# A change to a kernel

A Trainium2 kernel in raw Bass. Each change is traced through the code before it is run; then its result is given, and at the end why.

## The inputs

The reference program's inputs, by name, type and shape:

~~~text
r_dense_features: float32 [2048, 128]
ids: int32 [2048, 26]
tbl_0: float32 [12500, 128]
tbl_1: float32 [1000, 128]
tbl_2: float32 [12500, 128]
tbl_3: float32 [1000, 128]
tbl_4: float32 [125000, 128]
tbl_5: float32 [1000, 128]
tbl_6: float32 [1000, 128]
tbl_7: float32 [1000, 128]
tbl_8: float32 [1000, 128]
tbl_9: float32 [1000, 128]
tbl_10: float32 [12500, 128]
tbl_11: float32 [1000, 128]
tbl_12: float32 [12500, 128]
tbl_13: float32 [1000, 128]
tbl_14: float32 [12500, 128]
tbl_15: float32 [1250, 128]
tbl_16: float32 [1250, 128]
tbl_17: float32 [12500, 128]
tbl_18: float32 [1250, 128]
tbl_19: float32 [1000, 128]
tbl_20: float32 [12500, 128]
tbl_21: float32 [1000, 128]
tbl_22: float32 [12500, 128]
tbl_23: float32 [1250, 128]
tbl_24: float32 [12500, 128]
tbl_25: float32 [1000, 128]
W_top1: float32 [607, 512]
b_top1: float32 [512]
W_top2: float32 [512, 256]
b_top2: float32 [256]
W_top3: float32 [256, 1]
~~~

## The kernel

This version passes the check below. Lines that stand in the diff are not repeated here, as marked.

~~~python
from contextlib import ExitStack
import concourse.bass as bass
from concourse import mybir
F32 = mybir.dt.float32
F32R = mybir.dt.float32r
I32 = mybir.dt.int32
ALU = mybir.AluOpType
ACT = mybir.ActivationFunctionType
P = 128
QUAD = 32
PER = P // QUAD
TILES = 2
BANK = 512
NUM_TABLES = 26
SELECTED = [3, 5, 7, 9, 11, 13, 6, 8]
def runs(features):
    out, i = [], 0
    while i < len(features):
        step = features[i + 1] - features[i] if i + 1 < len(features) else 1
        n = 1
        while i + n < len(features) and features[i + n] - features[i + n - 1] == step:
            n += 1
        out.append((i, features[i], step, n))
        i += n
    return out
def dlrm_kernel(nc: bass.Bass, dense, ids, selected_ids, tables, W1, b1, W2, b2, W3, out):
    B, D = dense.shape
    NT = len(tables)
    F = NT + 1
    H1, H2 = W1.shape[1], W2.shape[1]
    PAIRS = F * (F - 1) // 2
    MACRO = TILES * P
    NM = B // MACRO
    KC = next(k for k in range(1, 9) if PAIRS % k == 0 and PAIRS // k <= P)
    KP = PAIRS // KC
# ... lines 36 to 67 stand in the diff
    Q_H1 = Q_CHUNK + KC
    Q_H2 = Q_H1 + N1
    Q_Y = Q_H2 + N2
    T_USES = Q_Y + 1
    assert T_USES % 2 == 0
    with ExitStack() as ctx:
        def sb(name, shape, dt=F32):
            return ctx.enter_context(nc.sbuf_tensor(name, shape, dt))
        def ps(name, shape):
            return ctx.enter_context(nc.psum_tensor(name, shape, F32))
        def sem(name):
            return ctx.enter_context(nc.semaphore(name))
        ident = sb("ident", [P, P])
        ids_sb = sb("ids_sb", [P, B // P, NT], I32)
        idx = [sb(f"idx{t}", [P, NT], I32) for t in range(TILES)]
        rows = [sb(f"rows{t}", [P, len(gathered_features), D]) for t in range(TILES)]
        x = [sb(f"x{t}", [D, P, QUAD]) for t in range(TILES)]
        dense_new = sb("dense_new", [D, PER, GROUPS])
# ... lines 86 to 111 stand in the diff
        hot = [sb(f"hot{i}", [VK, VC, MACRO], F32R) for i in range(HOTS)]
        picked = sb("picked", [D, NS, MACRO])
        x_ps = [ps(f"x_ps{i}", [P, 4, P]) for i in range(2)]
        gram_ps = [ps(f"gram_ps{i}", [P, UNIT_BANKS, BANK]) for i in range(2)]
        tail_ps = [ps(f"tail_ps{i}", [P, BANK]) for i in range(2)]
        ids_loaded = sem("ids_loaded")
        dense_loaded = [sem(f"dense_loaded{t}") for t in range(TILES)]
        weights_loaded = sem("weights_loaded")
        raw_loaded = [sem(f"raw_loaded{i}") for i in range(RAWS)]
        hi_ready = sem("hi_ready")
        lo_ready = sem("lo_ready")
        ids_all_loaded = [sem(f"ids_all_loaded{h}") for h in range(2)]
        iota_ready = sem("iota_ready")
        rows_ready = sem("rows_ready")
        ident_ready = sem("ident_ready")
        pads_ready = sem("pads_ready")
        w_summed = sem("w_summed")
        w_hi_ready = [sem("w_hi_ready_act"), sem("w_hi_ready_dve")]
# ... lines 130 to 136 stand in the diff
        joined = [sem(f"joined{t}") for t in range(TILES)]
        dense_hi_kept = sem("dense_hi_kept")
        dense_kept = sem("dense_kept")
        pairs_hi_moved = sem("pairs_hi_moved")
        h1_moved = sem("h1_moved")
        h1_split = sem("h1_split")
        gram_filled = sem("gram_filled")
        gram_moved = [sem("gram_moved_act"), sem("gram_moved_dve")]
        tail_begun = sem("tail_begun")
        tail_filled = sem("tail_filled")
        tail_moved = [sem(f"tail_moved{i}") for i in range(2)]
        stored = sem("stored")
        def wait(eng, s, value):
            if not isinstance(value, int) or value > 0:
                eng.wait_ge(s, value)
        block = ctx.enter_context(nc.Block())
        @block.sync
        def _(sp):
# ... lines 155 to 190 stand in the diff
            sp.wait_ge(stored, 16)
        @block.gpsimd
        def _(pool):
            def gather(m, t):
                tile = m * TILES + t
                pool.tensor_copy(idx[t][:], ids_sb[:, tile, :]).then_inc(idx_ready, 1)
# ... lines 197 to 203 stand in the diff
                                out=rows[t][:, i, :], out_offset=None, in_=tables[f - 1],
                                in_offset=bass.IndirectOffsetOnAxis(ap=idx[t][:, f - 1:f], axis=0),
                            ).then_inc(gathered[t][g], 16)
                        i += 1
            pool.iota(row_i[:], pattern=[[1, VC]], base=0, channel_multiplier=VC).then_inc(iota_ready, 1)
            pool.memset(ident[:], 0.0).then_inc(ident_ready, 1)
            pool.wait_ge(ident_ready, 1)
            pool.affine_select(out=ident[:], in_=ident[:], compare_op=ALU.not_equal, fill=1.0, base=0,
                               pattern=[[-1, P]], channel_multiplier=1).then_inc(ident_ready, 1)
            pool.wait_ge(ids_loaded, 16)
            for t in range(TILES):
# ... lines 215 to 221 stand in the diff
            def x_bank(m, k):
# ... lines 223 to 244 stand in the diff
                    for part in (table_hi, table_lo):
                        last = pe.matmul(bank, part[j][:, c, :], hot[j % HOTS][:, c, :],
# ... lines 247 to 285 stand in the diff
                        last = pe.transpose(bank[0:KP, s * GROUPS:(s + 1) * GROUPS],
                                            pairs[:, s, c * KP:(c + 1) * KP], ident[0:GROUPS, 0:GROUPS])
                    last.then_inc(tail_filled, 1)
            def product(bank, operands):
                steps = [(w[a], v[b]) for w, v in operands for a, b in ((0, 0), (0, 1), (1, 0))]
# ... lines 291 to 312 stand in the diff
                for s in range(PER):
                    for c in range(N2):
                        last = pe.matmul(bank[0:GROUPS, s:s + 1], h2[:, c, s * GROUPS:(s + 1) * GROUPS],
# ... lines 316 to 368 stand in the diff
                rows_s = slice(QUAD * s, QUAD * (s + 1))
                src = gram_ps[k % 2][rows_s, :, 0:PER_BANK * SW]
                src = src.rearrange("p b (i s f) -> p b i s f", s=PER, f=F)[:, :, :, s, :]
                dst = gram[rows_s, :, k * UNIT:(k + 1) * UNIT]
                last = copy(dst.rearrange("p f (b i) -> p b i f", b=UNIT_BANKS), src)
            return last
        def pair_columns(copy, q):
            for j, f0 in enumerate(pair_banks[q]):
                for i in range(2):
                    f = f0 + i
                    block_f = tail_ps[q % 2][i * GROUPS:(i + 1) * GROUPS, j * P:(j + 1) * P]
                    n = F - 1 - f
                    last = copy(pairs[:, :, first_pair[f]:first_pair[f] + n],
                                block_f.rearrange("p (s f) -> p s f", f=QUAD)[:, :, f + 1:F])
            return last
        @block.scalar
# ... lines 385 to 393 stand in the diff
                        copy(dense_new[:, :, t * QUAD:(t + 1) * QUAD],
                             x_ps[k % 2][:, 0, :].rearrange("p (g s) -> p s g", s=PER))
                    for i, f, step, n in runs(features):
# ... lines 397 to 405 stand in the diff
            def join(m, t):
                wait(act, gram_filled, (m - 1) * (TILES * UNITS) + (t + 1) * UNITS)
                for i in range(2):
                    act.wait_ge(x_moved[i], x_base(m) // 2)
                for i, f, step, n in runs(selected_features):
# ... lines 411 to 510 stand in the diff
            def copy(dst, src):
                return dve.tensor_copy(dst, src)
            def low_part(lo, whole, hi):
                return dve.tensor_tensor(lo, whole, hi.bitcast(F32), ALU.subtract)
# ... lines 515 to 528 stand in the diff
                    if c % HALF == HALF - 1:
                        last.then_inc(hot_ready, 1)
            def keep_dense(m):
                dve.wait_ge(dense_hi_kept, m + 1)
                low_part(dense_t[1][:], dense_new[:], dense_t[0][:]).then_inc(dense_kept, 1)
# ... lines 534 to 617 stand in the diff
        + ["W_top1", "b_top1", "W_top2", "b_top2", "W_top3"])
def kernel(**inputs):
    import numpy as _np
    import concourse.bacc as _bacc
    from concourse import mybir as _mybir
    from concourse.bass_utils import run_bass_kernel_spmd as _run
    nc = _bacc.Bacc("TRN2", target_bir_lowering=False, num_devices=1)
    given = {name: _np.ascontiguousarray(inputs[name]) for name in _INS}
    given["selected_ids"] = _np.ascontiguousarray(given["ids"].T[SELECTED])
    arrays, aps = {}, {}
    for name, a in given.items():
        arrays[f"in_{name}_dram"] = a
        aps[name] = nc.dram_tensor(f"in_{name}_dram", a.shape, _mybir.dt.from_np(a.dtype), kind="ExternalInput").ap()
    batch = inputs["r_dense_features"].shape[0]
    out = nc.dram_tensor("out_0_dram", (batch, 1), _mybir.dt.float32, kind="ExternalOutput").ap()
    dlrm_kernel(nc, aps["r_dense_features"], aps["ids"], aps["selected_ids"],
                [aps[f"tbl_{f}"] for f in range(NUM_TABLES)],
                aps["W_top1"], aps["b_top1"], aps["W_top2"], aps["b_top2"], aps["W_top3"], out)
    r = _run(nc, [arrays], core_ids=[0])
    return r.results[0]["out_0_dram"]
~~~

## The check

Each version is built for the chip and then run in the instruction-level simulator with its race detector on. The run must end, and the outputs must be finite and agree with the reference within bounds. A version can fail by a data race, a semaphore race, a deadlock, NaN or inf, wrong values, a read of memory that it has not written, or a refusal by the build. The simulator fills memory that was never written with NaN and refuses most reads of bytes that still belong to an earlier tile.

## Change 1, to the kernel above

~~~diff
--- before.py
+++ after.py
@@ -36,32 +36,47 @@
     N1, N2 = H1 // P, H2 // P
     GROUPS = MACRO // PER
     first_pair = [f * F - f * (f + 1) // 2 for f in range(F)]
-    assert D == P and F <= QUAD and MACRO <= BANK
+    assert D == P and F <= QUAD and MACRO <= BANK and (N1, N2) == (4, 2)
     NS = len(SELECTED)
     SROWS = tables[SELECTED[0]].shape[0]
     VC = 8
     VK = SROWS // VC
     assert all(tables[f].shape[0] == SROWS for f in SELECTED) and VK * VC == SROWS and VK <= P
     HALF = VC // 2
+    ID_PARTS = [range(0, (NS + 1) // 2), range((NS + 1) // 2, NS)]
     HOTS = 2
     RAWS = P * QUAD // (VC * D)
-    assert (KC + 2) * H1 + N1 * H2 <= P * QUAD
     PARTS = ("hi", "lo")
     selected_features = [f + 1 for f in SELECTED]
     gathered_features = [f for f in range(F) if f not in selected_features]
-    feature_groups = [gathered_features[i:i + 4] for i in range(0, len(gathered_features), 4)]
-    NG = len(feature_groups)
     assert gathered_features[0] == 0
+    quads = [gathered_features[i:i + 4] for i in range(0, len(gathered_features), 4)]
+    if NS % 2:
+        feature_groups = [quads, quads[:-1] + [quads[-1][:2], quads[-1][2:]]]
+    else:
+        feature_groups = [quads, quads]
     UNIT_BANKS = 2
     PER_BANK = 4
     UNIT = UNIT_BANKS * PER_BANK
     UNITS = P // PER // UNIT
     SW = PER * F
-    EARLY = NS // 2
-    X_USES = TILES * NG + NS
-    assert NS % 2 == 0 and X_USES % 2 == 0
+    def x_order(ahead):
+        def group(t, g0, g1=None):
+            return [("rows", t, g) for g in range(len(feature_groups[t]))[g0:g1]]
+        def table(*js):
+            return [("table", j) for j in js if j < NS and ahead]
+        return (group(0, 0, 2) + table(0) + group(0, 2, 4) + table(1) + group(0, 4) + table(2)
+                + group(1, 0, 4) + table(3) + group(1, 4) + table(4, 5, 6, 7))
+    X_USES = len(x_order(True))
+    assert X_USES % 2 == 0
     def x_base(m):
         return m * X_USES + NS
+    def x_use(m, *step):
+        if isinstance(m, int) and m < 0:
+            return X_USES - NS + step[1]
+        return x_order(not isinstance(m, int) or m < NM - 1).index(step)
+    def x_last(m, t):
+        return x_use(m, "rows", t, len(feature_groups[t]) - 1)
     assert F % 2 == 1 and 2 * GROUPS == P
     pair_banks = [list(range(f, min(f + 8, F - 1), 2)) for f in range(0, F - 1, 8)]
     Q_CHUNK = len(pair_banks)
@@ -86,26 +101,27 @@
         dense_t = [sb(f"dense_t_{part}", [D, PER, GROUPS], F32R) for part in PARTS]
         gram = sb("gram", [P, F, GROUPS])
         pairs = sb("pairs", [GROUPS, PER, PAIRS])
-        pairs_t = [sb(f"pairs_t_{part}", [KP, KC, MACRO], F32R) for part in PARTS]
+        pairs_t = sb("pairs_t", [KP, 2, KC, MACRO], F32R)
         w1d = [sb(f"w1d_{part}", [P, H1], F32R) for part in PARTS]
         w1p = [sb(f"w1p_{part}", [KP, KC, H1], F32R) for part in PARTS]
         w2 = [sb(f"w2_{part}", [P, N1, H2], F32R) for part in PARTS]
         w3 = sb("w3", [P, N2])
         bias1 = sb("bias1", [P, N1])
         bias2 = sb("bias2", [P, N2])
-        h1_new = [sb(f"h1_new{i}", [P, MACRO]) for i in range(2)]
-        h1 = [sb(f"h1_{part}", [P, N1, MACRO], F32R) for part in PARTS]
+        h1_new = sb("h1_new", [P, 2, MACRO])
+        h1 = sb("h1", [P, 2, N1, MACRO], F32R)
         h2 = sb("h2", [P, N2, MACRO])
         y = sb("y", [GROUPS, NM, PER])
         table_hi = [sb(f"table_hi{j}", [VK, VC, D], F32R) for j in range(NS)]
         table_lo = [sb(f"table_lo{j}", [VK, VC, D], F32R) for j in range(NS)]
-        x_flat = [x[t][:].rearrange("d b f -> d (b f)") for t in range(TILES)]
-        table_raw = [x_flat[0][0:VK, i * VC * D:(i + 1) * VC * D].rearrange("k (c d) -> k c d", c=VC)
-                     for i in range(RAWS)]
-        w1p_raw = x_flat[1][0:KP, 0:KC * H1].rearrange("k (c n) -> k c n", c=KC)
-        w1a_raw = x_flat[1][:, KC * H1:(KC + 1) * H1]
-        w1b_raw = x_flat[1][:, (KC + 1) * H1:(KC + 2) * H1]
-        w2_raw = x_flat[1][:, (KC + 2) * H1:(KC + 2) * H1 + N1 * H2].rearrange("p (c n) -> p c n", c=N1)
+        x_flat = x[1][:].rearrange("d b f -> d (b f)")
+        RAW = VC * D
+        table_raw = [x_flat[0:VK, i * RAW:(i + 1) * RAW].rearrange("k (c d) -> k c d", c=VC) for i in range(RAWS)]
+        w2_raw = x_flat[:, 0:N1 * H2].rearrange("p (c n) -> p c n", c=N1)
+        w1p_raw = x_flat[0:KP, RAW:RAW + KC * H1].rearrange("k (c n) -> k c n", c=KC)
+        w1a_raw = h1_new[:].rearrange("p a b -> p (a b)")
+        w1b_raw = h2[:].rearrange("p c b -> p (c b)")
+        assert NS >= RAWS >= 3 and N1 * H2 <= RAW and KC * H1 <= 2 * RAW and 2 * MACRO == H1 == N2 * MACRO
         row_i = sb("row_i", [P, VC], I32)
         row_f = sb("row_f", [P, VC])
         ids_all = sb("ids_all", [P, NS, MACRO], I32)
@@ -130,7 +146,7 @@
         w_lo_ready = sem("w_lo_ready")
         idx_ready = sem("idx_ready")
         gathers_begun = sem("gathers_begun")
-        gathered = [[sem(f"gathered{t}_{g}") for g in range(NG)] for t in range(TILES)]
+        gathered = [[sem(f"gathered{t}_{g}") for g in range(len(feature_groups[t]))] for t in range(TILES)]
         hot_ready = sem("hot_ready")
         x_filled = sem("x_filled")
         x_moved = [sem(f"x_moved{i}") for i in range(2)]
@@ -155,36 +171,41 @@
             def load_dense(m, t):
                 sp.dma_start(rows[t][:, 0, :], dense[bass.ds((m * TILES + t) * P, P), :]).then_inc(dense_loaded[t], 16)
             def load_ids_all(m, h):
-                js = slice(h * NS // 2, (h + 1) * NS // 2)
+                js = slice(ID_PARTS[h][0], ID_PARTS[h][-1] + 1)
                 src = selected_ids[js, bass.ds(m * MACRO, MACRO)]
                 sp.dma_start(ids_all[:, js, :], src.partition_broadcast(P)).then_inc(ids_all_loaded[h], 16)
             sp.dma_start(ids_sb[:], ids.rearrange("(t p) f -> p t f", p=P)).then_inc(ids_loaded, 16)
+            load_ids_all(0, 0)
             for j in range(NS):
                 if j >= RAWS:
                     sp.wait_ge(hi_ready, j - RAWS + 1)
                     sp.wait_ge(lo_ready, j - RAWS + 1)
                 src = tables[SELECTED[j]].rearrange("(k c) d -> k c d", c=VC)
                 sp.dma_start(table_raw[j % RAWS], src).then_inc(raw_loaded[j % RAWS], 16)
-                if j < 2:
-                    load_ids_all(0, j)
-                elif j < 4:
-                    load_dense(0, j - 2)
+                if j == 0:
+                    load_ids_all(0, 1)
+                elif j <= TILES:
+                    load_dense(0, j - 1)
             sp.dma_start(w1a_raw, W1[0:D, :]).then_inc(weights_loaded, 16)
             sp.dma_start(w1b_raw, W1[D + PAIRS:, :]).then_inc(weights_loaded, 16)
-            sp.dma_start(w1p_raw, W1[D:D + PAIRS, :].rearrange("(c k) n -> k c n", k=KP)).then_inc(weights_loaded, 16)
-            sp.dma_start(w2_raw, W2.rearrange("(c p) n -> p c n", p=P)).then_inc(weights_loaded, 16)
             sp.dma_start(w3[:], W3.rearrange("(c p) o -> p (c o)", p=P),
                          allow_slow_non_contiguous=True).then_inc(weights_loaded, 16)
             sp.dma_start(bias1[:], b1.rearrange("(c p) -> p c", p=P),
                          allow_slow_non_contiguous=True).then_inc(weights_loaded, 16)
             sp.dma_start(bias2[:], b2.rearrange("(c p) -> p c", p=P),
                          allow_slow_non_contiguous=True).then_inc(weights_loaded, 16)
+            for n, (raw, src) in enumerate(((w2_raw, W2.rearrange("(c p) n -> p c n", p=P)),
+                                            (w1p_raw, W1[D:D + PAIRS, :].rearrange("(c k) n -> k c n", k=KP)))):
+                taken = max(j for j in range(NS) if j % RAWS in ((0,), (1, 2))[n]) + 1
+                sp.wait_ge(hi_ready, taken)
+                sp.wait_ge(lo_ready, taken)
+                sp.dma_start(raw, src).then_inc(weights_loaded, 16)
             with sp.Fori(1, NM) as m:
                 for h in range(2):
-                    sp.wait_ge(hot_ready, (m - 1) * (2 * NS) + NS * (h + 1))
+                    sp.wait_ge(hot_ready, (m - 1) * (2 * NS) + 2 * (ID_PARTS[h][-1] + 1))
                     load_ids_all(m, h)
                 for t in range(TILES):
-                    sp.wait_ge(x_filled, x_base(m - 1) + (t + 1) * NG + t * EARLY)
+                    sp.wait_ge(x_filled, x_base(m - 1) + x_last(m - 1, t) + 1)
                     load_dense(m, t)
             sp.wait_ge(tail_moved[Q_Y % 2], 1 + T_USES // 2 * NM)
             sp.dma_start(out.rearrange("(m g s) o -> g m (s o)", m=NM, s=PER), y[:]).then_inc(stored, 16)
@@ -197,7 +218,7 @@
                 pool.wait_ge(idx_ready, tile + 1)
                 pool.sem_inc(gathers_begun, 1)
                 i = 0
-                for g, features in enumerate(feature_groups):
+                for g, features in enumerate(feature_groups[t]):
                     for f in features:
                         if f > 0:
                             pool.indirect_dma_start(
@@ -215,7 +236,7 @@
                 gather(0, t)
             with pool.Fori(1, NM) as m:
                 for t in range(TILES):
-                    pool.wait_ge(x_filled, x_base(m - 1) + (t + 1) * NG + t * EARLY)
+                    pool.wait_ge(x_filled, x_base(m - 1) + x_last(m - 1, t) + 1)
                     gather(m, t)
         @block.tensor
         def _(pe):
@@ -223,22 +244,23 @@
                 n = x_base(m) // 2 + k // 2
                 wait(pe, x_moved[k % 2], n)
                 return x_ps[k % 2]
-            def transposes(m, t, k0):
-                i = 0
-                for g, features in enumerate(feature_groups):
+            def transposes(m, t, g0, g1):
+                for g in range(g0, g1):
+                    features = feature_groups[t][g]
                     pe.wait_ge(gathered[t][g], (m + 1) * 16 * sum(f > 0 for f in features))
                     if features[0] == 0:
                         pe.wait_ge(dense_loaded[t], (m + 1) * 16)
-                    bank = x_bank(m, k0 + g)
-                    for j in range(len(features)):
-                        last = pe.transpose(bank[:, j, :], rows[t][:, i, :], ident[:])
-                        i += 1
+                    bank = x_bank(m, x_use(m, "rows", t, g))
+                    for j, f in enumerate(features):
+                        last = pe.transpose(bank[:, j, :], rows[t][:, gathered_features.index(f), :], ident[:])
                     last.then_inc(x_filled, 1)
-            def select(m, j, k):
+            def select(m, j):
+                if j >= NS:
+                    return
                 if isinstance(m, int) and m < 0:
                     pe.wait_ge(hi_ready, j + 1)
                     pe.wait_ge(lo_ready, j + 1)
-                bank = x_bank(m, k)[:].rearrange("p a b -> p (a b)")[:, 0:MACRO]
+                bank = x_bank(m, x_use(m, "table", j))[:].rearrange("p a b -> p (a b)")[:, 0:MACRO]
                 for c in range(VC):
                     if c % HALF == 0:
                         pe.wait_ge(hot_ready, (m + 1) * (2 * NS) + (2 * j + c // HALF + 1))
@@ -247,39 +269,42 @@
                                          start=(c == 0 and part is table_hi),
                                          stop=(c == VC - 1 and part is table_lo))
                 last.then_inc(x_filled, 1)
-            def gram_products(m, t, u0, u1, k_end):
-                if u0 == 0:
+            def gram_products(m, t, u):
+                if u == 0:
+                    if isinstance(m, int) and m == 0:
+                        pe.wait_ge(pads_ready, t + 1)
                     for i in range(2):
-                        pe.wait_ge(x_moved[i], x_base(m) // 2 + (k_end + 1 - i) // 2)
+                        pe.wait_ge(x_moved[i], x_base(m) // 2 + (x_last(m, t) + 2 - i) // 2)
                     pe.wait_ge(joined[t], m + 1)
-                for u in range(u0, u1):
-                    k = t * UNITS + u
-                    for e in range(2):
-                        wait(pe, gram_moved[e], m * (TILES * UNITS) + (k - 1))
-                    for i in range(UNIT):
-                        a = PER * (u * UNIT + i)
-                        last = pe.matmul(
-                            gram_ps[k % 2][:, i // PER_BANK, (i % PER_BANK) * SW:(i % PER_BANK + 1) * SW],
-                            x[t][:, a:a + PER, :], x[t][:, a:a + PER, 0:F], start=True, stop=True)
-                    last.then_inc(gram_filled, 1)
+                k = t * UNITS + u
+                for e in range(2):
+                    wait(pe, gram_moved[e], m * (TILES * UNITS) + (k - 1))
+                for i in range(UNIT):
+                    a = PER * (u * UNIT + i)
+                    last = pe.matmul(
+                        gram_ps[k % 2][:, i // PER_BANK, (i % PER_BANK) * SW:(i % PER_BANK + 1) * SW],
+                        x[t][:, a:a + PER, :], x[t][:, a:a + PER, 0:F], start=True, stop=True)
+                last.then_inc(gram_filled, 1)
             def tail_bank(m, q):
                 pe.wait_ge(tail_moved[q % 2], m * (T_USES // 2) + (q // 2 + 1))
                 return tail_ps[q % 2]
             def tail_ready(m, q):
                 pe.wait_ge(tail_moved[0], m * (T_USES // 2) + ((q + 1) // 2 + 1))
                 pe.wait_ge(tail_moved[1], m * (T_USES // 2) + (q // 2 + 1))
-            def pair_transposes(m):
-                for e in range(2):
-                    pe.wait_ge(gram_moved[e], (m + 1) * (TILES * UNITS))
-                for q, features in enumerate(pair_banks):
+            def pair_transposes(m, q0, q1):
+                if q0 == 0:
+                    for e in range(2):
+                        pe.wait_ge(gram_moved[e], (m + 1) * (TILES * UNITS))
+                for q in range(q0, q1):
                     bank = tail_bank(m, q)
-                    for j, f in enumerate(features):
+                    for j, f in enumerate(pair_banks[q]):
                         last = pe.transpose(bank[:, j * P:(j + 1) * P],
                                             gram[:, f:f + 2, :].rearrange("p f g -> p (f g)"), ident[:])
                     last.then_inc(tail_filled, 1)
-            def chunk_transposes(m):
-                tail_ready(m, Q_CHUNK)
-                for c in range(KC):
+            def chunk_transposes(m, c0, c1):
+                if c0 == 0:
+                    tail_ready(m, Q_CHUNK)
+                for c in range(c0, c1):
                     bank = tail_bank(m, Q_CHUNK + c)
                     pe.sem_inc(tail_begun, 1)
                     for s in range(PER):
@@ -291,22 +316,23 @@
                 for i, (w, v) in enumerate(steps):
                     last = pe.matmul(bank, w, v, start=(i == 0), stop=(i == len(steps) - 1))
                 last.then_inc(tail_filled, 1)
-            def layer1(m, n0, n1):
-                if n0 == 0:
+            def layer1(m, n):
+                if n == 0:
                     tail_ready(m, Q_H1)
                     pe.wait_ge(dense_kept, m + 1)
-                for n in range(n0, n1):
-                    bank = tail_bank(m, Q_H1 + n)[:, 0:MACRO]
-                    cols = slice(n * P, (n + 1) * P)
-                    operands = [([w[:, cols] for w in w1d], [v[:].rearrange("p s g -> p (s g)") for v in dense_t])]
-                    operands += [([w[:, c, cols] for w in w1p], [v[:, c, :] for v in pairs_t]) for c in range(KC)]
-                    product(bank, operands)
-            def layer2(m):
-                pe.wait_ge(h1_split, 1 + (m + 1) * N1)
-                for n in range(N2):
-                    bank = tail_bank(m, Q_H2 + n)[:, 0:MACRO]
-                    cols = slice(n * P, (n + 1) * P)
-                    product(bank, [([w[:, c, cols] for w in w2], [v[:, c, :] for v in h1]) for c in range(N1)])
+                bank = tail_bank(m, Q_H1 + n)[:, 0:MACRO]
+                cols = slice(n * P, (n + 1) * P)
+                operands = [([w[:, cols] for w in w1d], [v[:].rearrange("p s g -> p (s g)") for v in dense_t])]
+                operands += [([w[:, c, cols] for w in w1p], [pairs_t[:, i, c, :] for i in range(2)])
+                             for c in range(KC)]
+                product(bank, operands)
+            def layer2(m, n):
+                if n == 0:
+                    pe.wait_ge(h1_split, 1 + (m + 1) * N1)
+                bank = tail_bank(m, Q_H2 + n)[:, 0:MACRO]
+                cols = slice(n * P, (n + 1) * P)
+                product(bank, [([w[:, c, cols] for w in w2], [h1[:, i, c, :] for i in range(2)])
+                               for c in range(N1)])
             def layer3(m):
                 tail_ready(m, Q_Y)
                 bank = tail_bank(m, Q_Y)
@@ -316,53 +342,67 @@
                                          w3[:, c:c + 1], start=(c == 0), stop=(c == N2 - 1))
                 last.then_inc(tail_filled, 1)
             def macro_tile(m, before, ahead):
-                k1 = NG + (EARLY if ahead else 0)
-                transposes(m, 0, 0)
-                if ahead:
-                    select(m, 0, NG)
-                if before:
-                    pair_transposes(m - 1)
-                gram_products(m, 0, 0, 2, NG)
-                if ahead:
-                    select(m, 1, NG + 1)
-                gram_products(m, 0, 2, 4, NG)
-                if before:
-                    chunk_transposes(m - 1)
-                if ahead:
-                    select(m, 2, NG + 2)
-                if before:
-                    layer1(m - 1, 0, 2)
-                if ahead:
-                    select(m, 3, NG + 3)
-                if before:
-                    layer1(m - 1, 2, 4)
-                transposes(m, 1, k1)
-                if ahead:
-                    select(m, 4, k1 + NG)
-                if before:
-                    layer2(m - 1)
-                gram_products(m, 1, 0, 2, k1 + NG)
-                if ahead:
-                    select(m, 5, k1 + NG + 1)
+                transposes(m, 0, 0, 2)
+                if before:
+                    pair_transposes(m - 1, 0, 2)
+                if ahead:
+                    select(m, 0)
+                transposes(m, 0, 2, 4)
+                if before:
+                    pair_transposes(m - 1, 2, Q_CHUNK)
+                if ahead:
+                    select(m, 1)
+                transposes(m, 0, 4, len(feature_groups[0]))
+                if before:
+                    chunk_transposes(m - 1, 0, 2)
+                if ahead:
+                    select(m, 2)
+                gram_products(m, 0, 0)
+                if before:
+                    chunk_transposes(m - 1, 2, KC)
+                for u in range(1, UNITS):
+                    transposes(m, 1, u - 1, u)
+                    gram_products(m, 0, u)
+                    if before:
+                        layer1(m - 1, u - 1)
+                transposes(m, 1, UNITS - 1, UNITS)
+                if ahead:
+                    select(m, 3)
+                if before:
+                    layer1(m - 1, N1 - 1)
+                transposes(m, 1, UNITS, len(feature_groups[1]))
+                if ahead:
+                    select(m, 4)
+                if before:
+                    layer2(m - 1, 0)
+                gram_products(m, 1, 0)
+                if before:
+                    layer2(m - 1, 1)
+                gram_products(m, 1, 1)
+                if ahead:
+                    select(m, 5)
                 if before:
                     layer3(m - 1)
-                gram_products(m, 1, 2, 4, k1 + NG)
-                if ahead:
-                    for j in range(6, NS):
-                        select(m, j, k1 + NG + j - EARLY)
+                gram_products(m, 1, 2)
+                if ahead:
+                    select(m, 6)
+                gram_products(m, 1, 3)
+                if ahead:
+                    select(m, 7)
             for j in range(NS):
-                select(-1, j, X_USES - NS + j)
+                select(-1, j)
             pe.wait_ge(ident_ready, 2)
-            pe.wait_ge(pads_ready, TILES)
+            macro_tile(0, False, True)
             pe.wait_ge(w_lo_ready, 3)
-            macro_tile(0, False, True)
             with pe.Fori(1, NM - 1) as m:
                 macro_tile(m, True, True)
             macro_tile(NM - 1, True, False)
-            pair_transposes(NM - 1)
-            chunk_transposes(NM - 1)
-            layer1(NM - 1, 0, N1)
-            layer2(NM - 1)
+            pair_transposes(NM - 1, 0, Q_CHUNK)
+            chunk_transposes(NM - 1, 0, KC)
+            for n in range(N1):
+                layer1(NM - 1, n)
+            for n in range(N2):
+                layer2(NM - 1, n)
             layer3(NM - 1)
         def gram_quadrants(copy, e, k):
             for s in (2 * e, 2 * e + 1):
@@ -385,9 +425,10 @@
         def _(act):
             def copy(dst, src):
                 return act.activation(dst, src, ACT.Copy)
-            def transposes(m, t, k0):
-                for g, features in enumerate(feature_groups):
-                    k = k0 + g
+            def transposes(m, t, g0, g1):
+                for g in range(g0, g1):
+                    features = feature_groups[t][g]
+                    k = x_use(m, "rows", t, g)
                     act.wait_ge(x_filled, x_base(m) + (k + 1))
                     if g == 0:
                         wait(act, dense_kept, m)
@@ -397,9 +438,12 @@
                         last = copy(x[t][:, :, f:f + (n - 1) * step + 1:step],
                                     x_ps[k % 2][:, i:i + n, :].rearrange("p f b -> p b f"))
                     last.then_inc(x_moved[k % 2], 1)
-            def select(m, j, k):
+            def select(m, j):
+                if j >= NS:
+                    return
                 if not (isinstance(m, int) and m < 0):
                     act.wait_ge(joined[1], m + 1)
+                k = x_use(m, "table", j)
                 act.wait_ge(x_filled, x_base(m) + (k + 1))
                 src = x_ps[k % 2][:].rearrange("p a b -> p (a b)")[:, 0:MACRO]
                 copy(picked[:, j, :], src).then_inc(x_moved[k % 2], 1)
@@ -411,100 +455,113 @@
                     last = copy(x[t][:, :, f:f + (n - 1) * step + 1:step],
                                 picked[:, i:i + n, t * P:(t + 1) * P].rearrange("p f b -> p b f"))
                 last.then_inc(joined[t], 1)
-            def keep_dense(m, moved):
-                for i in range(2):
-                    act.wait_ge(x_moved[i], moved)
+            def keep_dense(m):
+                for t in range(TILES):
+                    k = x_use(m, "rows", t, 0)
+                    act.wait_ge(x_moved[k % 2], x_base(m) // 2 + (k // 2 + 1))
                 copy(dense_t[0][:], dense_new[:]).then_inc(dense_hi_kept, 1)
-            def gram_products(m, t, u0, u1):
-                for k in range(t * UNITS + u0, t * UNITS + u1):
-                    act.wait_ge(gram_filled, m * (TILES * UNITS) + (k + 1))
-                    gram_quadrants(copy, 0, k).then_inc(gram_moved[0], 1)
-            def pair_transposes(m):
-                for q in range(0, Q_CHUNK, 2):
-                    act.wait_ge(tail_filled, m * T_USES + (q + 1))
-                    pair_columns(copy, q).then_inc(tail_moved[0], 1)
-            def chunk_transposes(m):
-                for c in range(KC):
+            def gram_products(m, t, u):
+                k = t * UNITS + u
+                act.wait_ge(gram_filled, m * (TILES * UNITS) + (k + 1))
+                gram_quadrants(copy, 0, k).then_inc(gram_moved[0], 1)
+            def pair_transposes(m, q):
+                act.wait_ge(tail_filled, m * T_USES + (q + 1))
+                pair_columns(copy, q).then_inc(tail_moved[0], 1)
+            def chunk_transposes(m, c0, c1):
+                for c in range(c0, c1):
                     q = Q_CHUNK + c
                     act.wait_ge(tail_filled, m * T_USES + (q + 1))
-                    copy(pairs_t[0][:, c, :], tail_ps[q % 2][0:KP, 0:MACRO]).then_inc(pairs_hi_moved, 1)
-            def layer1(m, n0, n1):
-                for n in range(n0, n1):
-                    q = Q_H1 + n
-                    act.wait_ge(tail_filled, m * T_USES + (q + 1))
-                    act.wait_ge(h1_split, m * N1 + n)
-                    src = tail_ps[q % 2][:, 0:MACRO]
-                    act.activation(h1_new[n % 2][:], src, ACT.Relu, bias=bias1[:, n:n + 1]).then_inc(h1_moved, 1)
-                    act.activation(h1[0][:, n, :], src, ACT.Relu,
-                                   bias=bias1[:, n:n + 1]).then_inc(tail_moved[q % 2], 1)
-            def layer2(m):
-                for n in range(N2):
-                    q = Q_H2 + n
-                    act.wait_ge(tail_filled, m * T_USES + (q + 1))
-                    act.activation(h2[:, n, :], tail_ps[q % 2][:, 0:MACRO], ACT.Relu,
-                                   bias=bias2[:, n:n + 1]).then_inc(tail_moved[q % 2], 1)
+                    copy(pairs_t[:, 0, c, :], tail_ps[q % 2][0:KP, 0:MACRO]).then_inc(pairs_hi_moved, 1)
+            def layer1(m, n):
+                q = Q_H1 + n
+                act.wait_ge(tail_filled, m * T_USES + (q + 1))
+                act.wait_ge(h1_split, m * N1 + n)
+                src = tail_ps[q % 2][:, 0:MACRO]
+                act.activation(h1_new[:, n % 2, :], src, ACT.Relu, bias=bias1[:, n:n + 1]).then_inc(h1_moved, 1)
+                act.activation(h1[:, 0, n, :], src, ACT.Relu, bias=bias1[:, n:n + 1]).then_inc(tail_moved[q % 2], 1)
+            def layer2(m, n):
+                q = Q_H2 + n
+                act.wait_ge(tail_filled, m * T_USES + (q + 1))
+                act.activation(h2[:, n, :], tail_ps[q % 2][:, 0:MACRO], ACT.Relu,
+                               bias=bias2[:, n:n + 1]).then_inc(tail_moved[q % 2], 1)
             def layer3(m):
                 act.wait_ge(tail_filled, m * T_USES + (Q_Y + 1))
                 copy(y[:, m, :], tail_ps[Q_Y % 2][0:GROUPS, 0:PER]).then_inc(tail_moved[Q_Y % 2], 1)
             def macro_tile(m, before, ahead):
-                k1 = NG + (EARLY if ahead else 0)
-                if before:
-                    keep_dense(m - 1, x_base(m) // 2)
+                transposes(m, 0, 0, 2)
+                if before:
+                    pair_transposes(m - 1, 0)
                 join(m, 0)
-                transposes(m, 0, 0)
                 join(m, 1)
                 if ahead:
-                    select(m, 0, NG)
-                if before:
-                    pair_transposes(m - 1)
-                gram_products(m, 0, 0, 2)
-                if ahead:
-                    select(m, 1, NG + 1)
-                gram_products(m, 0, 2, 4)
-                if before:
-                    chunk_transposes(m - 1)
-                if ahead:
-                    select(m, 2, NG + 2)
-                if before:
-                    layer1(m - 1, 0, 2)
-                if ahead:
-                    select(m, 3, NG + 3)
-                if before:
-                    layer1(m - 1, 2, 4)
-                transposes(m, 1, k1)
-                if ahead:
-                    select(m, 4, k1 + NG)
-                if before:
-                    layer2(m - 1)
-                gram_products(m, 1, 0, 2)
-                if ahead:
-                    select(m, 5, k1 + NG + 1)
+                    select(m, 0)
+                transposes(m, 0, 2, 4)
+                if before:
+                    pair_transposes(m - 1, 2)
+                if ahead:
+                    select(m, 1)
+                transposes(m, 0, 4, len(feature_groups[0]))
+                if before:
+                    chunk_transposes(m - 1, 0, 2)
+                if ahead:
+                    select(m, 2)
+                gram_products(m, 0, 0)
+                if before:
+                    chunk_transposes(m - 1, 2, KC)
+                else:
+                    act.wait_ge(lo_ready, NS)
+                    act.wait_ge(w_lo_ready, 3)
+                for u in range(1, UNITS):
+                    transposes(m, 1, u - 1, u)
+                    gram_products(m, 0, u)
+                    if before:
+                        layer1(m - 1, u - 1)
+                transposes(m, 1, UNITS - 1, UNITS)
+                if ahead:
+                    select(m, 3)
+                if before:
+                    layer1(m - 1, N1 - 1)
+                keep_dense(m)
+                transposes(m, 1, UNITS, len(feature_groups[1]))
+                if ahead:
+                    select(m, 4)
+                if before:
+                    layer2(m - 1, 0)
+                gram_products(m, 1, 0)
+                if before:
+                    layer2(m - 1, 1)
+                gram_products(m, 1, 1)
+                if ahead:
+                    select(m, 5)
                 if before:
                     layer3(m - 1)
-                gram_products(m, 1, 2, 4)
-                if ahead:
-                    for j in range(6, NS):
-                        select(m, j, k1 + NG + j - EARLY)
+                gram_products(m, 1, 2)
+                if ahead:
+                    select(m, 6)
+                gram_products(m, 1, 3)
+                if ahead:
+                    select(m, 7)
             act.nop().then_inc(tail_moved[0], 1)
             for j in range(NS):
                 act.wait_ge(raw_loaded[j % RAWS], 16 * (j // RAWS + 1))
                 copy(table_hi[j][:], table_raw[j % RAWS]).then_inc(hi_ready, 1)
                 if j > 0:
-                    select(-1, j - 1, X_USES - NS + j - 1)
+                    select(-1, j - 1)
+            select(-1, NS - 1)
             act.wait_ge(weights_loaded, 16 * 7)
             copy(w1p[0][:], w1p_raw)
             copy(w2[0][:], w2_raw).then_inc(w_hi_ready[0], 1)
-            select(-1, NS - 1, X_USES - 1)
-            act.wait_ge(pads_ready, TILES)
             macro_tile(0, False, True)
             with act.Fori(1, NM - 1) as m:
                 macro_tile(m, True, True)
             macro_tile(NM - 1, True, False)
-            keep_dense(NM - 1, x_base(NM - 1) // 2 + NG)
-            pair_transposes(NM - 1)
-            chunk_transposes(NM - 1)
-            layer1(NM - 1, 0, N1)
-            layer2(NM - 1)
+            for q in range(0, Q_CHUNK, 2):
+                pair_transposes(NM - 1, q)
+            chunk_transposes(NM - 1, 0, KC)
+            for n in range(N1):
+                layer1(NM - 1, n)
+            for n in range(N2):
+                layer2(NM - 1, n)
             layer3(NM - 1)
         @block.vector
         def _(dve):
@@ -515,14 +572,16 @@
             def selected(m, j):
                 if isinstance(m, int) and m == 0:
                     return j + 1
-                return x_base(m - 1) + (NG + j if j < EARLY else 2 * NG + j) + 1
+                return x_base(m - 1) + (x_use(m - 1, "table", j) + 1)
             def build_hot(m, j, c0=0, c1=VC):
+                if j >= NS:
+                    return
                 if c0 == 0:
-                    dve.wait_ge(ids_all_loaded[j // (NS // 2)], (m + 1) * 16)
+                    dve.wait_ge(ids_all_loaded[0 if j in ID_PARTS[0] else 1], (m + 1) * 16)
                     if j >= HOTS:
                         dve.wait_ge(x_filled, selected(m, j - HOTS))
                     elif not (isinstance(m, int) and m == 0):
-                        dve.wait_ge(x_filled, selected(m - 1, j - HOTS + NS))
+                        dve.wait_ge(x_filled, selected(m - 1, NS - HOTS + j))
                 for c in range(c0, c1):
                     last = dve.tensor_scalar(hot[j % HOTS][:, c, :], ids_all[0:VK, j, :],
                                              row_f[0:VK, c:c + 1], None, ALU.is_equal)
@@ -534,84 +593,90 @@
             def gram_products(m, k):
                 dve.wait_ge(gram_filled, m * (TILES * UNITS) + (k + 1))
                 gram_quadrants(copy, 1, k).then_inc(gram_moved[1], 1)
-            def pair_transposes(m):
-                for q in range(1, Q_CHUNK, 2):
-                    dve.wait_ge(tail_filled, m * T_USES + (q + 1))
-                    pair_columns(copy, q).then_inc(tail_moved[1], 1)
-            def chunk_transposes(m):
-                for c in range(KC):
+            def pair_transposes(m, q):
+                dve.wait_ge(tail_filled, m * T_USES + (q + 1))
+                pair_columns(copy, q).then_inc(tail_moved[1], 1)
+            def chunk_transposes(m, c0, c1):
+                for c in range(c0, c1):
                     q = Q_CHUNK + c
                     dve.wait_ge(pairs_hi_moved, m * KC + (c + 1))
-                    low_part(pairs_t[1][:, c, :], tail_ps[q % 2][0:KP, 0:MACRO],
-                             pairs_t[0][:, c, :]).then_inc(tail_moved[q % 2], 1)
+                    low_part(pairs_t[:, 1, c, :], tail_ps[q % 2][0:KP, 0:MACRO],
+                             pairs_t[:, 0, c, :]).then_inc(tail_moved[q % 2], 1)
             def layer1(m, n):
                 dve.wait_ge(h1_moved, m * N1 + (n + 1))
                 dve.wait_ge(tail_moved[(Q_H1 + n) % 2], m * (T_USES // 2) + ((Q_H1 + n) // 2 + 2))
-                low_part(h1[1][:, n, :], h1_new[n % 2][:], h1[0][:, n, :]).then_inc(h1_split, 1)
+                low_part(h1[:, 1, n, :], h1_new[:, n % 2, :], h1[:, 0, n, :]).then_inc(h1_split, 1)
             def macro_tile(m, before, ahead):
                 hots = build_hot if ahead else lambda *a: None
-                if before:
-                    keep_dense(m - 1)
                 hots(m + 1, 0)
+                if before:
+                    pair_transposes(m - 1, 1)
                 hots(m + 1, 1)
                 if before:
-                    pair_transposes(m - 1)
+                    pair_transposes(m - 1, 3)
+                hots(m + 1, 2, 0, HALF)
+                if before:
+                    chunk_transposes(m - 1, 0, 2)
+                else:
+                    split_weights()
+                hots(m + 1, 2, HALF, VC)
                 gram_products(m, 0)
+                if before:
+                    chunk_transposes(m - 1, 2, KC)
                 gram_products(m, 1)
-                hots(m + 1, 2, 0, HALF)
+                if before:
+                    layer1(m - 1, 0)
+                hots(m + 1, 3, 0, HALF)
                 gram_products(m, 2)
-                hots(m + 1, 2, HALF, VC)
+                if before:
+                    layer1(m - 1, 1)
+                hots(m + 1, 3, HALF, VC)
                 gram_products(m, 3)
                 if before:
-                    chunk_transposes(m - 1)
-                hots(m + 1, 3, 0, HALF)
-                if before:
-                    layer1(m - 1, 0)
-                hots(m + 1, 3, HALF, VC)
-                if before:
-                    layer1(m - 1, 1)
+                    layer1(m - 1, 2)
                 hots(m + 1, 4)
                 if before:
-                    layer1(m - 1, 2)
                     layer1(m - 1, 3)
-                hots(m + 1, 5)
+                keep_dense(m)
+                hots(m + 1, 5, 0, HALF)
                 gram_products(m, UNITS)
+                hots(m + 1, 5, HALF, VC)
                 hots(m + 1, 6, 0, HALF)
                 gram_products(m, UNITS + 1)
                 hots(m + 1, 6, HALF, VC)
                 gram_products(m, UNITS + 2)
-                hots(m + 1, 7, 0, HALF)
+                hots(m + 1, 7)
                 gram_products(m, UNITS + 3)
-                hots(m + 1, 7, HALF, VC)
+            def split_weights():
+                dve.wait_ge(weights_loaded, 16 * 7)
+                dve.tensor_tensor(w1a_raw, w1a_raw, w1b_raw, ALU.add).then_inc(w_summed, 1)
+                dve.wait_ge(w_summed, 1)
+                copy(w1d[0][:], w1a_raw).then_inc(w_hi_ready[1], 1)
+                dve.wait_ge(w_hi_ready[0], 1)
+                low_part(w1p[1][:], w1p_raw, w1p[0][:]).then_inc(w_lo_ready, 1)
+                low_part(w2[1][:], w2_raw, w2[0][:]).then_inc(w_lo_ready, 1)
+                dve.wait_ge(w_hi_ready[1], 1)
+                low_part(w1d[1][:], w1a_raw, w1d[0][:]).then_inc(w_lo_ready, 1)
+                dve.wait_ge(lo_ready, NS)
+                dve.wait_ge(w_lo_ready, 3)
+                dve.memset(x[1][:, :, F:QUAD], 0.0).then_inc(pads_ready, 1)
             dve.nop().then_inc(tail_moved[1], 1)
             dve.nop().then_inc(h1_split, 1)
+            dve.memset(x[0][:, :, F:QUAD], 0.0).then_inc(pads_ready, 1)
             dve.wait_ge(iota_ready, 1)
             copy(row_f[:], row_i[:]).then_inc(rows_ready, 1)
             dve.wait_ge(rows_ready, 1)
             for j in range(NS):
+                build_hot(0, j)
                 dve.wait_ge(hi_ready, j + 1)
                 low_part(table_lo[j][:], table_raw[j % RAWS], table_hi[j][:]).then_inc(lo_ready, 1)
-                build_hot(0, j)
-            dve.wait_ge(weights_loaded, 16 * 7)
-            dve.tensor_tensor(w1a_raw, w1a_raw, w1b_raw, ALU.add).then_inc(w_summed, 1)
-            dve.wait_ge(w_summed, 1)
-            copy(w1d[0][:], w1a_raw).then_inc(w_hi_ready[1], 1)
-            dve.wait_ge(w_hi_ready[0], 1)
-            low_part(w1p[1][:], w1p_raw, w1p[0][:]).then_inc(w_lo_ready, 1)
-            low_part(w2[1][:], w2_raw, w2[0][:]).then_inc(w_lo_ready, 1)
-            dve.wait_ge(w_hi_ready[1], 1)
-            low_part(w1d[1][:], w1a_raw, w1d[0][:]).then_inc(w_lo_ready, 1)
-            dve.wait_ge(lo_ready, NS)
-            dve.wait_ge(w_lo_ready, 3)
-            for t in range(TILES):
-                dve.memset(x[t][:, :, F:QUAD], 0.0).then_inc(pads_ready, 1)
             macro_tile(0, False, True)
             with dve.Fori(1, NM - 1) as m:
                 macro_tile(m, True, True)
             macro_tile(NM - 1, True, False)
-            keep_dense(NM - 1)
-            pair_transposes(NM - 1)
-            chunk_transposes(NM - 1)
+            for q in range(1, Q_CHUNK, 2):
+                pair_transposes(NM - 1, q)
+            chunk_transposes(NM - 1, 0, KC)
             for n in range(N1):
                 layer1(NM - 1, n)
 _INS = (["r_dense_features", "ids"] + [f"tbl_{f}" for f in range(NUM_TABLES)]
~~~

### Trace

1. Hunks in order.
- Constants: adds `ID_PARTS`, `x_order`, `x_use`, `x_last`; `feature_groups` becomes per tile; `NG` and `EARLY` go.
- Buffers: `pairs_t`, `h1`, `h1_new` merge into single tensors. All raw staging moves: `table_raw`, `w2_raw`, `w1p_raw` into `x[1]`, `w1a_raw` into `h1_new`, `w1b_raw` into `h2`.
- `gathered`: length per tile.
- sync: ids earlier, weights order, waits on `hi_ready`/`lo_ready` before `w2_raw` and `w1p_raw`, new `x_filled` thresholds.
- gpsimd: same thresholds.
- tensor: finer interleaving, `pads_ready` wait inside `gram_products`, `w_lo_ready` wait moved after macro tile 0.
- scalar: `keep_dense` moved into its own macro tile, new order, the `pads_ready` wait before macro tile 0 removed, waits on `lo_ready` and `w_lo_ready` inside macro tile 0.
- vector: `split_weights` moved into macro tile 0, `x[0]` pads zeroed first, `x[1]` pads last.

2. Numbers. F=27, PAIRS=351, KC=3, KP=117, MACRO=256, GROUPS=64, UNITS=4, NS=8, RAWS=4. There are 19 gathered features, so five groups per tile, and NS is even, so both tiles use `quads`. `x_order(True)` gives r00:0, r01:1, t0:2, r02:3, r03:4, t1:5, r04:6, t2:7, r10..r13:8..11, t3:12, r14:13, t4..t7:14..17. X_USES = 18, as before, and even. For m=-1, `x_use` gives 10+j and `x_base(-1)` = -10, so the count is j. The last macro tile has uses 0..9 in both PE and ACT order. In both sync and gpsimd, `x_last(m - 1, t)` sees an expression and takes the full order; m-1 never exceeds NM-2, so that is right.

3. Staging shapes. `RAW` = 1024; four slots fill the 4096 elements of `x[1]`. `w2_raw` is elements 0..1023, exactly slot 0. `w1p_raw` is elements 1024..2559 on 117 partitions, inside slots 1 and 2. `w1a_raw` and `w1b_raw` are 512 each, matching `h1_new` and `h2`. The new assertion holds: 2*256 = 512 = 2*256.

4. Do the weight DMAs overwrite table data still being read? For slot 0, `taken` is 4+1 = 5; for slots 1 and 2 it is 6+1 = 7. Both `hi_ready` and `lo_ready` are waited at those values, which covers the last readers. Seven DMAs still increment `weights_loaded`, and both readers wait for 16*7 = 112, the full sum. Closed.

5. Prologue on vector: `build_hot(0, j)` now precedes `low_part` for table j. Its wait for j>=2 is `x_filled` >= j-1, so `select(-1, j-2)`, which needs `lo_ready` j-1, already produced. No cycle.

6. Who orders readers of `x[1]` staging against the first writes of `x[1]` as features? The readers of its weight blocks on vector are in `split_weights`: `low_part(w1p[1][:], w1p_raw, w1p[0][:])` and `low_part(w2[1][:], w2_raw, w2[0][:])`. In macro tile 0 vector runs `hots(1, 0)`, `hots(1, 1)`, `hots(1, 2, 0, HALF)`, then `split_weights()`. The `hots(1, 2, ...)` piece waits `x_filled` >= 8+2+1 = 11.
Scalar's writes of `x[1]` come from `transposes(0, 1, ...)` and from `join(0, 1)`. The transposes follow `act.wait_ge(lo_ready, NS)` and `act.wait_ge(w_lo_ready, 3)`, so they are ordered.

7. Is `join(0, 1)` also behind those waits? Scalar's macro tile reads `transposes(m, 0, 0, 2)`, `join(m, 0)`, `join(m, 1)`, `select(m, 0)`, ..., `gram_products(m, 0, 0)`, and only then, in the `else` branch, the two waits. So `join(0, 1)` comes well before them.
Its own waits: `wait(act, gram_filled, (m - 1) * (TILES * UNITS) + (t + 1) * UNITS)` gives -8+8 = 0, which emits nothing. `act.wait_ge(x_moved[i], x_base(m) // 2)` gives 4 on each, met by the eight prologue selects. It then copies `picked` into `x[1][:, :, f:...]` for features 4, 6, 8, 10, 12, 14, 7, 9.

8. Do bytes overlap? An element of `x[1]` is b*32+f. For b from 32 to 79 these lie in 1024..2559, the `w1p_raw` range; for b from 0 to 31 they lie in `w2_raw`. Eight columns of every 32 in both weight blocks are overwritten.

9. Could some indirect chain put `low_part` before the join? Scalar's waits before `join(0, 1)` are `weights_loaded` 112, `x_moved` 4, and `x_filled` up to 10. Those `x_filled` values come from PE transposes of groups r00 and r01, which wait on gathers, `dense_loaded`, `ident_ready` and `x_moved`. The PE's `pe.wait_ge(w_lo_ready, 3)` is now after `macro_tile(0, False, True)`, so no PE increment that scalar waits for before `join(0, 1)` carries it. Vector's prologue `lo_ready` increments cover table data only. Nothing on scalar's path depends on `split_weights`.
The reverse order does not exist either: vector waits for `x_filled` 11, whose PE `select(0, 0)` needs `x_moved[0]` >= 5. That comes from scalar's r00 copy, before the joins. `w_hi_ready[0]` is also earlier. So a scalar write and a vector read of the same bytes are unordered on every schedule. The removed scalar wait on `pads_ready` was what previously closed this.

10. Consequence in data: if the join lands first, `w1p[1]` and `w2[1]` hold picked-row values minus the high part in those columns, finite but wrong. The detector needs only the missing order.

11. Remaining places. Pads of `x[1]`: the memset touches f=27..31 while scalar's transposes touch gathered f below 27, so bytes are disjoint; PE waits `pads_ready` 2 before `gram_products(0, 1, 0)`. Pads of `x[0]` no longer share with staging.

12. `h1_new` and `h2` staging: first real writes are in scalar's `layer1(0, 0)` in macro tile 1, after `w_lo_ready` 3. Closed. `keep_dense(m)` on scalar follows `layer1(m - 1, N1 - 1)`, whose `tail_filled` wait covers PE's last read of `dense_t`; its `x_moved` waits are at k=0 and k=8, giving base/2+1 and base/2+5. `dense_new` reuse waits `dense_kept` >= m. Closed.

13. `picked`: `select(m, 0)` waits `joined[1]` >= m+1, after both joins. `gram` reuse: `gram_products(m, 0, 0)` follows PE's pair transposes of m-1 in queue order; the Trainium skill's PSUM page says matmuls start and complete in program order. No cycle appears in macro tile 0: `split_weights` waits only on the weight DMAs, scalar copies made before the tile, and vector's own increments.

14. Weighing: one fault, certain on every schedule, in macro tile 0: `join(0, 1)` writes `x[1]` unordered with the vector reads of `w1p_raw` and `w2_raw`. Wrong values would be the secondary effect. The forecast is a data race.

Verdict before the run: it fails with a data race (chance of passing: 4 in 100).

### Result

The version failed with a data race.

~~~text
RaceCondition: Single-core race (core 0)
WRITE(x1) without proper synchronization with prior op READ(x1) which is Activation instruction #17, but this WRITE is only synchronized with Activation instructions through #16.
Prior Instruction I-1863 : ACT Activation wait:S[weights_loaded]>=112 out=[dt.float32r@w1p_hi_set:[[1536, 117], [1, 1536]]] in=[dt.float32@x1_set+1024:[[4096, 117], [1, 1536]], 0, 1, 0] func=ActivationFunctionType.Copy 
Current Instruction I-1877 : ACT Activation wait:S[x_moved1]>=4 out=[dt.float32@x1_set+4:[[4096, 128], [32, 128], [2, 6]]] in=[dt.float32@picked_set+128:[[2048, 128], [1, 128], [256, 6]], 0, 1, 0] func=ActivationFunctionType.Copy 
~~~

## Trying a fix

Steps 7 to 9 place the fault: I-1877 is `join(0, 1)` writing features 4 to 14 of `x1`. I-1863, instruction #17, is scalar's own read of `w1p_raw`, which lacks the same guard as the vector reads in step 6. `pads_ready` at `TILES` covers both engines before the join.

~~~diff
--- before.py
+++ after.py
@@ -493,4 +493,6 @@
                     pair_transposes(m - 1, 0)
                 join(m, 0)
+                if not before:
+                    act.wait_ge(pads_ready, TILES)
                 join(m, 1)
                 if ahead:
@@ -509,7 +511,4 @@
                 if before:
                     chunk_transposes(m - 1, 2, KC)
-                else:
-                    act.wait_ge(lo_ready, NS)
-                    act.wait_ge(w_lo_ready, 3)
                 for u in range(1, UNITS):
                     transposes(m, 1, u - 1, u)
~~~

Vector's second pad memset follows its waits for `w_hi_ready[0]`, `lo_ready` 8 and `w_lo_ready` 3, so its increment orders every staging read before the join. The new risk is a cycle: `split_weights` needs `x_filled` 11, hence `select(0, 0)` on the PE and `x_moved[0]` 5. Scalar's r00 copy supplies that before the new wait, so none closes. A fault hidden in the reordered macro tiles is the remaining risk. Chance of passing: 87 in 100.

The patched version passed the check.

The run confirms that the two hunks together remove the reported race; neither was run alone, and the patched version was not run on a chip. The patch cures the fault. It also puts the second pad memset before `join(0, 1)`, a little more order than the staging needs. In macro tile 0, scalar's copies of the later x[0] transposes and of the first selects now stand behind `split_weights`. Moving the two removed waits, on `lo_ready` and `w_lo_ready`, up to just before `join(0, 1)` would order the same staging reads without the memset.

## Why change 1 failed

The deciding rule, as the message applies it, is that a compute write on ScalarE must be synchronized with all earlier compute reads of the same bytes, its own engine's included. Before the change, scalar's `pads_ready` wait ahead of macro tile 0 gave that order.

A chip could be harmed: vector's `low_part` reads are unordered too, and the Trainium skill's architecture page says engines synchronize only through semaphores. No run printed here shows wrong low parts. No run printed here settles whether the ScalarE pair alone would go wrong on a chip.

The trace in hindsight. Steps 7 to 9 decided it. The trace named vector's `low_part` reads as the other party; the message names scalar's own `w1p_raw` copy, left unordered by the same missing wait.

Step 12 is false in "first real writes are in scalar's `layer1(0, 0)`" for `h2`: that call writes `h1_new` and `h1`, and `h2` is first written by `layer2(0, 0)`, later in the same macro tile and still after `w_lo_ready` 3, which in the patched version is covered by `pads_ready` 2. Its k=0 and k=8 for `keep_dense` hold only while tables are selected ahead: in the last macro tile the second use is k=5, with threshold base/2+3.

Step 1 is false where it says that `w2_raw` and `w1p_raw` move into `x[1]`: both were already slices of `x_flat[1]`, and only their offsets change. Of the three, only `table_raw` is new there.

Step 9's list of scalar's waits is incomplete. It leaves out the `raw_loaded` waits, and `x_filled` 1 to 8 come from PE's prologue selects, not from transposes. None of these depends on `split_weights`, so the step's conclusion stands.

The failing run settles that `join(0, 1)` lacks an order. The patched version's pass shows no further race reported in the parts closed by steps 4, 5, 11 and 13. The trace named no second fault.

To carry over. When staging data moves into a buffer that compute later fills, list every engine's reads of the staging, the writer's own included, and check that the first write of any kind, here `join(0, 1)` and not only the transposes, comes after a wait that covers them.
